# A change to a kernel

A Trainium2 kernel in Tile for eight cores. Each change is traced through the code before it is run; then its result is given, and at the end why.

## The inputs

From the reference program:

~~~python
kernel_name = 'mk_prb_d1_jaxref_r4_e6b66f'
~~~

The reference program's inputs, by name, type and shape, before any split over the cores:

~~~text
L0_attn_x: bfloat16 [1, 4096, 512]
L0_attn_W_attn: bfloat16 [1536, 512]
L0_attn_W_proj: bfloat16 [512, 512]
L0_attn_w_std: bfloat16 [16]
L0_attn_w_rec: bfloat16 [16]
L0_ffn_gate_w: bfloat16 [512, 1536]
L0_ffn_up_w: bfloat16 [512, 1536]
L0_ffn_down_w: bfloat16 [1536, 512]
L0_ffn_gate_scale: bfloat16 [1536]
L0_ffn_up_scale: bfloat16 [1536]
L0_ffn_down_scale: bfloat16 [512]
~~~

## The kernel

This version passes the check below.

~~~python
import concourse.tile as tile
import concourse.bass as bass
from concourse import mybir
from concourse.masks import make_identity
from concourse.kernels.custom_comms.mesh import tile_mesh_allgather_device, tile_mesh_alltoall_device
FP = mybir.dt.float32
BF = mybir.dt.bfloat16
U16 = mybir.dt.uint16
U32 = mybir.dt.uint32
BUD = 1.0
ALU = mybir.AluOpType
AF = mybir.ActivationFunctionType
RG = [list(range(8))]
def input_shard_spec():
    ax = ("core_a", "core_b", "hbm")
    return {
        "L0_attn_w_std": (ax,),
        "L0_attn_w_rec": (ax,),
        "L0_ffn_gate_w": (("core_a", "core_b"), "hbm"),
        "L0_ffn_up_w": (("core_a", "core_b"), "hbm"),
        "L0_ffn_down_w": (("core_a", "core_b"), "hbm"),
    }
def kernel(tc, ins, outs):
    nc = tc.nc
    P = 128
    F = 256
    x2 = ins["L0_attn_x"][0]
    Wa = ins["L0_attn_W_attn"]
    Wp = ins["L0_attn_W_proj"]
    out2 = outs[0][0]
    pid = nc.partition_id()
    NCH, NS = 8, 4
    SC = 1.0 / (32.0 ** 0.5)
    ET = mybir.EngineType
    with tc.sbuf_pool(name="const", bufs=1) as cp, \
         tc.sbuf_pool(name="work", bufs=3) as wp, \
         tc.sbuf_pool(name="pp", bufs=7) as ppool, \
         tc.psum_pool(name="psc", bufs=3) as psc, \
         tc.psum_pool(name="pso", bufs=1) as pso, \
         tc.psum_pool(name="psm", bufs=1) as psm, \
         tc.manual_schedule(engines={ET.PE, ET.Activation, ET.DVE, ET.Pool, ET.SP}):
        xv = x2.rearrange("(t p) c -> p t c", p=P)
        xst = {}
        def load_x(j):
            xst[j] = wp.tile([P, 4, 512], BF, name="xs", bufs=4)
            if j == 0:
                for i in range(4):
                    nc.sync.dma_start(out=xst[0][:, i, :], in_=xv[:, i, :])
            else:
                nc.sync.dma_start(out=xst[j][:], in_=xv[:, 4 * j:4 * j + 4, :])
        wraw = cp.tile([P, 512], BF, name="wraw")
        wvraw = cp.tile([64, 512], BF, name="wvraw")
        wsr = cp.tile([P, 2, 2], BF, name="wsr")
        load_x(0)
        nc.scalar.dma_start(out=wsr[:, 0, :], in_=ins["L0_attn_w_std"][:].partition_broadcast(P))
        nc.scalar.dma_start(out=wsr[:, 1, :], in_=ins["L0_attn_w_rec"][:].partition_broadcast(P))
        nc.gpsimd.dma_start(out=wraw[0:48, :], in_=Wa[bass.ds(pid * 48, 48), :])
        nc.gpsimd.dma_start(out=wraw[48:96, :], in_=Wa[bass.ds(pid * 48 + 384, 48), :])
        nc.gpsimd.dma_start(out=wraw[96:112, :], in_=Wa[bass.ds(pid * 16 + 1280, 16), :])
        nc.gpsimd.dma_start(out=wraw[112:128, :], in_=Wa[bass.ds(pid * 16 + 1408, 16), :])
        nc.gpsimd.dma_start(out=wvraw[:, :], in_=Wa[bass.ds(pid * 64 + 768, 64), :])
        load_x(1)
        load_x(2)
        fraw = cp.tile([P, 3, 768], BF, name="fraw")
        nc.sync.dma_start(out=fraw[:, 0, :], in_=ins["L0_ffn_gate_w"][:])
        nc.sync.dma_start(out=fraw[:, 1, :], in_=ins["L0_ffn_up_w"][:])
        nc.sync.dma_start(out=fraw[:, 2, :].rearrange("p (k i) -> p k i", k=3), in_=ins["L0_ffn_down_w"][:].rearrange("(k p) i -> p k i", p=P))
        load_x(3)
        ident = cp.tile([P, P], BF, name="ident")
        make_identity(nc, ident[:])
        mask = cp.tile([P, P], BF, name="mask")
        nc.gpsimd.memset(mask[:], 1.0)
        nc.gpsimd.affine_select(out=mask[:], in_=mask[:], pattern=[[1, P]], compare_op=ALU.is_ge, fill=0.0, base=0, channel_multiplier=-1)
        shiftt = cp.tile([P, 1], FP, name="shiftt")
        nc.gpsimd.memset(shiftt[:], -60.0)
        wpr = cp.tile([P, 4, 512], BF, name="wpr")
        nc.sync.dma_start(out=wpr[:], in_=Wp[:].rearrange("(k p) c -> p k c", p=P))
        gsr = cp.tile([P, 2, 12], BF, name="gsr")
        nc.sync.dma_start(out=gsr[:, 0, :], in_=ins["L0_ffn_gate_scale"][:].rearrange("(b p) -> p b", p=P))
        nc.sync.dma_start(out=gsr[:, 1, :], in_=ins["L0_ffn_up_scale"][:].rearrange("(b p) -> p b", p=P))
        dsb = cp.tile([P, 512], BF, name="dsb")
        nc.sync.dma_start(out=dsb[:], in_=ins["L0_ffn_down_scale"][:].partition_broadcast(P))
        xres = cp.tile([P, NS, 512], BF, name="xres")
        xrv = x2.rearrange("(s r p) c -> p s r c", p=P, r=8)
        for s in range(NS):
            nc.gpsimd.dma_start(out=xres[:, s, :], in_=xrv[:, s, bass.ds(pid, 1), :].rearrange("p o c -> p (o c)"))
        mt2 = psm.tile([P, 2, F], FP, name="mt2")
        mcnt = [0]
        def mslot():
            mcnt[0] += 1
            return mt2[:, mcnt[0] % 2, :]
        def mslot_bf(n=P):
            return mslot().bitcast(BF).rearrange("p (k t) -> p k t", k=4)[:, :, 0:n]
        def rsqrt(y, v, n):
            t = wp.tile([P, 8], FP, name="nt")[:, 0:n]
            nc.vector.tensor_scalar(t.bitcast(U32), v.bitcast(U32), 1, None, op0=ALU.logical_shift_right)
            nc.vector.tensor_scalar(y.bitcast(U32), t.bitcast(U32), -1, 0x5f3759df, op0=ALU.mult, op1=ALU.add)
            for _ in range(3):
                nc.vector.tensor_tensor(t, y, y, op=ALU.mult)
                nc.vector.scalar_tensor_tensor(t, t, -0.5, v, op0=ALU.mult, op1=ALU.mult)
                nc.vector.scalar_tensor_tensor(y, t, 1.5, y, op0=ALU.add, op1=ALU.mult)
        xnS = [cp.tile([P, 4, 1024], BF, name=f"xnS{s}") for s in range(NS)]
        xnT = [xnS[j // 2][:, :, (j % 2) * 512:(j % 2) * 512 + 512] for j in range(NCH)]
        QT = [cp.tile([P, 512], BF, name=f"QT{j}") for j in range(NCH)]
        KT = [cp.tile([P, 256], BF, name=f"KT{j}") for j in range(NCH)]
        Vx = [cp.tile([P, 4, 2, 33], BF, name=f"Vx{j}") for j in range(NCH)]
        for j in range(NCH):
            nc.gpsimd.memset(Vx[j][:, :, :, 32:33], 1.0)
        aall = [cp.tile([P, 8, 64], BF, name=f"aall{s}") for s in range(NS)]
        wT = cp.tile([P, 4, 2, 2, 32], BF, name="wT")
        wvT = cp.tile([P, 4, 64], BF, name="wvT")
        wpT = cp.tile([P, 4, 512], BF, name="wpT")
        def ln_chunk(j):
            stats = wp.tile([P, 4, 6], FP, name="stats")
            mv = wp.tile([P, 4, 2], FP, name="mv")
            var = wp.tile([P, 4], FP, name="var")
            rstd = wp.tile([P, 4], FP, name="rstd")
            nmr = wp.tile([P, 4], FP, name="nmr")
            for i in range(4):
                nc.vector.bn_stats(out=stats[:, i, :], in_=xst[j][:, i, :])
                nc.vector.bn_aggr(out=mv[:, i, :], in_=stats[:, i, :])
            nc.vector.tensor_scalar(var[:], mv[:, :, 1], 1e-5, None, op0=ALU.add)
            rsqrt(rstd[:], var[:], 4)
            nc.vector.scalar_tensor_tensor(nmr[:], mv[:, :, 0], -1.0, rstd[:], op0=ALU.mult, op1=ALU.mult)
            for i in range(4):
                xn = wp.tile([P, 512], BF, name="xn", bufs=8)
                eng = nc.vector if j < 2 else nc.gpsimd
                eng.tensor_scalar(xn[:], xst[j][:, i, :], rstd[:, i:i + 1], nmr[:, i:i + 1], op0=ALU.mult, op1=ALU.add)
                yield xn
            if j + 4 < NCH:
                load_x(j + 4)
        def head_scalars():
            wsf = cp.tile([P, 4], FP, name="wsf")
            rs = cp.tile([P, 4], FP, name="rs")
            um = cp.tile([P, 2], FP, name="um")
            ca = cp.tile([P, 2], FP, name="ca")
            cb = cp.tile([P, 2], FP, name="cb")
            sq = cp.tile([P, 4], FP, name="sq")
            wsr2 = wsr[:].rearrange("p a b -> p (a b)")
            nc.vector.tensor_scalar(wsf[:], wsr2, 1e-8, None, op0=ALU.max)
            rsqrt(rs[:], wsf[:], 4)
            nc.vector.tensor_tensor(sq[:], rs[:], wsf[:], op=ALU.mult)
            nc.vector.tensor_scalar(um[:], wsr[:, 1, :], 0.1, None, op0=ALU.is_gt)
            nc.vector.tensor_tensor(cb[:], um[:], sq[:, 2:4], op=ALU.mult)
            nc.vector.tensor_scalar(um[:], um[:], -1.0, 1.0, op0=ALU.mult, op1=ALU.add)
            nc.vector.tensor_tensor(ca[:], um[:], sq[:, 0:2], op=ALU.mult)
            return sq, ca, cb
        def prep_w(sq, ca, cb):
            ptw = mslot_bf()
            for k in range(4):
                nc.tensor.transpose(ptw[:, k, :], wraw[:, k * P:(k + 1) * P], ident[:])
            lowt = cp.tile([P, 4, 4, 8], FP, name="lowt")
            for q in range(2):
                for h in range(2):
                    nc.vector.tensor_scalar(wT[:, :, q, h, 0:24], ptw[:, :, q * 48 + h * 24:q * 48 + h * 24 + 24], sq[:, h:h + 1], None, op0=ALU.mult)
                    own = ptw[:, :, 96 + q * 16 + h * 8:96 + q * 16 + h * 8 + 8]
                    oth = ptw[:, :, 96 + (1 - q) * 16 + h * 8:96 + (1 - q) * 16 + h * 8 + 8]
                    nc.vector.tensor_scalar(lowt[:, :, 2 * q + h, :], own, ca[:, h:h + 1], None, op0=ALU.mult)
                    nc.vector.scalar_tensor_tensor(wT[:, :, q, h, 24:32], oth, cb[:, h:h + 1], lowt[:, :, 2 * q + h, :], op0=ALU.mult, op1=ALU.add)
            ptv = mslot_bf(64)
            for k in range(4):
                nc.tensor.transpose(ptv[:, k, :], wvraw[:, k * P:(k + 1) * P], ident[0:64, 0:64])
            nc.vector.tensor_copy(wvT[:], ptv)
        def prep_chunk(j, lns):
            for i in range(4):
                xn = lns[i]
                pt = mslot_bf()
                for k in range(4):
                    nc.tensor.transpose(pt[:, k, :], xn[:, k * P:(k + 1) * P], ident[:])
                if j < 2:
                    nc.scalar.copy(xnT[j][:, :, i * P:(i + 1) * P], pt)
                else:
                    nc.vector.tensor_copy(xnT[j][:, :, i * P:(i + 1) * P], pt)
                yield 0.3
            if j + 1 < NCH:
                lnq[j + 1] = list(ln_chunk(j + 1))
            for hf in range(2):
                c0 = hf * F
                pq = mslot()
                for k in range(4):
                    nc.tensor.matmul(pq, lhsT=wT[:, k].rearrange("p a b c -> p (a b c)"), rhs=xnT[j][:, k, c0:c0 + F], start=(k == 0), stop=(k == 3))
                nc.vector.tensor_copy(QT[j][0:64, c0:c0 + F], pq[0:64, :])
                for par in range(2):
                    nc.vector.tensor_copy(KT[j][64 * par:64 * par + 64, hf * P:(hf + 1) * P], pq[64:128, par * P:(par + 1) * P])
                if j < 1:
                    nc.vector.tensor_copy(QT[j][64:128, c0:c0 + F], QT[j][0:64, c0:c0 + F])
                else:
                    nc.gpsimd.tensor_copy(QT[j][64:128, c0:c0 + F], QT[j][0:64, c0:c0 + F])
                yield 0.53
            pv = mslot().rearrange("p (i d) -> p i d", i=4)
            for i in range(4):
                for k in range(4):
                    nc.tensor.matmul(pv[:, i, :], lhsT=xnT[j][:, k, i * P:(i + 1) * P], rhs=wvT[:, k, :], start=(k == 0), stop=(k == 3))
                if i % 2 == 0:
                    yield 0.27
            nc.vector.tensor_copy(Vx[j][:, :, :, 0:32], pv.rearrange("p i (h d) -> p i h d", h=2))
            yield 0.27
        fe = wp.tile([P, 3 * 768], BF, name="fe", tag="yall", bufs=1)
        fall_ = cp.tile([P, 8, 3 * 768], BF, name="fall")
        fall = fall_[:]
        def quant():
            fr = fraw[:].rearrange("p a b -> p (a b)")
            nc.vector.tensor_scalar(fe[:].bitcast(U16), fr.bitcast(U16), 0x7F80, None, op0=ALU.bitwise_and)
            nc.vector.tensor_scalar(fe[:], fe[:], 2.0 ** -6, 24.0, op0=ALU.max, op1=ALU.mult)
            nc.vector.tensor_tensor(fr, fr, fe[:], op=ALU.add)
            nc.vector.tensor_tensor(fr, fr, fe[:], op=ALU.subtract)
            tile_mesh_allgather_device(tc, fall, fr, "R p f -> S p R f", replica_groups=RG)
            yield 0.0
        base = [cp.tile([P, 512], FP, name=f"base{s}") for s in range(NS)]
        hT = [cp.tile([P, 12, F], BF, name=f"hT{u}") for u in range(2)]
        xo = [cp.tile([P, 4, F], BF, name=f"xo{u}") for u in range(2)]
        def ffn():
            gsf = cp.tile([P, 12], FP, name="gsf")
            usf = cp.tile([P, 12], FP, name="usf")
            nc.vector.tensor_copy(gsf[:], gsr[:, 0, :])
            nc.vector.tensor_scalar(usf[:], gsr[:, 1, :], 0.5, None, op0=ALU.mult)
            def wblk(which, k, b):
                a = which * 768 + (b % 6) * P
                return fall[:, 2 * k + b // 6, a:a + P]
            def up(u, g, w):
                for b in range(4 * g, 4 * g + 4):
                    pu = mslot()
                    for k in range(4):
                        nc.tensor.matmul(pu, lhsT=wblk(1, k, b), rhs=xo[u][:, k, :], start=(k == 0), stop=(k == 3))
                    nc.vector.scalar_tensor_tensor(hT[u][:, b, :], pu, usf[:, b:b + 1], w[:, b % 4, :], op0=ALU.mult, op1=ALU.mult)
                    yield 0.53
            prev = None
            for u in range(2):
                for s2 in range(2):
                    s = 2 * u + s2
                    xsv = xnS[s][:].rearrange("p k (r t) -> p k r t", r=8)
                    nc.vector.tensor_copy(xo[u][:, :, s2 * P:(s2 + 1) * P], xsv[:, :, bass.ds(pid, 1), :].rearrange("p k o t -> p k (o t)"))
                for g in range(3):
                    gb = wp.tile([P, 4, F], BF, name="gb", bufs=2)
                    th = wp.tile([P, 4, F], BF, name="th", bufs=2)
                    w = wp.tile([P, 4, F], BF, name="w", bufs=2)
                    for b in range(4 * g, 4 * g + 4):
                        pg = mslot()
                        for k in range(4):
                            nc.tensor.matmul(pg, lhsT=wblk(0, k, b), rhs=xo[u][:, k, :], start=(k == 0), stop=(k == 3))
                        nc.vector.tensor_scalar(gb[:, b % 4, :], pg, gsf[:, b:b + 1], None, op0=ALU.mult)
                        yield 0.53
                    nc.scalar.activation(th[:], gb[:], AF.Tanh, scale=0.5)
                    nc.gpsimd.tensor_scalar(th[:], th[:], 1.0, None, op0=ALU.add)
                    nc.gpsimd.tensor_tensor(w[:], th[:], gb[:], op=ALU.mult)
                    if prev is not None:
                        yield from up(*prev)
                    prev = (u, g, w)
            yield from up(*prev)
            for s in range(NS):
                u, s2 = s // 2, s % 2
                for hf in range(2):
                    pd = mslot()
                    for b in range(12):
                        nc.tensor.matmul(pd, lhsT=hT[u][:, b, s2 * P:(s2 + 1) * P], rhs=fall[:, 2 * (b // 3) + hf, 1536 + (b % 3) * F:1536 + (b % 3) * F + F], start=(b == 0), stop=(b == 11))
                        if b % 4 == 3 and b < 11:
                            yield 0.53
                    nc.vector.tensor_tensor(base[s][:, hf * F:(hf + 1) * F], pd, dsb[:, hf * F:(hf + 1) * F], op=ALU.mult)
                    yield 0.53
                nc.gpsimd.tensor_tensor(base[s][:], base[s][:], xres[:, s, :], op=ALU.add)
        def prep_proj():
            for o in range(4):
                pt = mslot_bf()
                for k in range(4):
                    nc.tensor.transpose(pt[:, k, :], wpr[:, o, k * P:(k + 1) * P], ident[:])
                nc.vector.tensor_copy(wpT[:, :, o * P:(o + 1) * P], pt)
                yield 0.3
        ars = {}
        def exchange(s):
            ars[s] = cp.tile([P, 8, 64], BF, name=f"ar{s}")
            tile_mesh_alltoall_device(tc, ars[s][:], aall[s][:], replica_groups=RG)
        def finish(s):
            arf = ars[s][:].rearrange("p r f -> p (r f)")
            pt = mslot_bf()
            for k in range(4):
                nc.tensor.transpose(pt[:, k, :], arf[:, k * P:(k + 1) * P], ident[:])
            aT = wp.tile([P, 4, P], BF, name="aT")
            nc.vector.tensor_copy(aT[:], pt)
            yield 0.3
            y = wp.tile([P, 512], BF, name="y")
            for hf in range(2):
                pj = mslot()
                for k in range(4):
                    nc.tensor.matmul(pj, lhsT=aT[:, k, :], rhs=wpT[:, k, hf * F:(hf + 1) * F], start=(k == 0), stop=(k == 3))
                nc.vector.tensor_tensor(y[:, hf * F:(hf + 1) * F], pj, base[s][:, hf * F:(hf + 1) * F], op=ALU.add)
                yield 0.53
            yall = wp.tile([P, 8, 512], BF, name="yall", tag="yall", bufs=1)
            tile_mesh_allgather_device(tc, yall[:], y[:], "R p f -> S p R f", replica_groups=RG)
            nc.sync.dma_start(out=out2[1024 * s:1024 * (s + 1), :].rearrange("(r p) c -> p r c", p=P), in_=yall[:])
        bursts = [(j, m) for j in range(NCH) for m in range(2 * j + 2)]
        pss, pts, pos = {}, {}, {}
        def geom(j, kt):
            off = max(kt - 4 * j, 0) * P
            return off, 512 - off
        def scores(b):
            j, m = b
            pss[b] = [psc.tile([P, 2, 512], FP, name="ps") for _ in range(2)]
            for par in range(2):
                kt = 2 * m + par
                off, n = geom(j, kt)
                jj = kt // 4
                c = ((kt % 4) // 2) * P
                for h in range(2):
                    r = 64 * par + 32 * h
                    nc.tensor.matmul(pss[b][par][:, h, 0:n], lhsT=KT[jj][r:r + 32, c:c + P], rhs=QT[j][r:r + 32, off:512], start=True, stop=True)
        def exps(b):
            j, m = b
            pts[b] = []
            for par in range(2):
                kt = 2 * m + par
                off, n = geom(j, kt)
                p = ppool.tile([P, 2, 512], BF, name="pt")
                nc.scalar.activation(p[:, :, 0:n], pss[b][par][:, :, 0:n], AF.Exp, scale=SC, bias=shiftt[:])
                if kt >= 4 * j:
                    nc.vector.tensor_tensor(p[:, :, 0:P], p[:, :, 0:P], mask[:].rearrange("p (o f) -> p o f", o=1).broadcast_to([P, 2, P]), op=ALU.mult)
                pts[b].append(p)
        def av(b):
            j, m = b
            if m == 0:
                pos[j] = pso.tile([P, 4, 2, 33], FP, name="po")
            po = pos[j]
            for par in range(2):
                kt = 2 * m + par
                off, n = geom(j, kt)
                for qb in range(off // P, 4):
                    for h in range(2):
                        nc.tensor.matmul(po[:, qb, h, :], lhsT=pts[b][par][:, h, qb * P - off:(qb + 1) * P - off], rhs=Vx[kt // 4][:, kt % 4, h, :], start=(kt == 0 and qb == 0 and h == 0), stop=(kt == 4 * j + qb), skip_group_check=True)
            if m == 2 * j + 1:
                rl = wp.tile([P, 4, 2, 1], FP, name="rl")
                nc.vector.reciprocal(rl[:], po[:, :, :, 32:33])
                nc.vector.tensor_tensor(aall[j // 2][:, 4 * (j % 2):4 * (j % 2) + 4, :].rearrange("p q (h d) -> p q h d", h=2), po[:, :, :, 0:32], rl[:].broadcast_to([P, 4, 2, 32]), op=ALU.mult)
        from collections import deque
        queue = deque()
        done = set()
        def run(budget=None, until=None):
            t = 0.0
            while queue:
                if until is not None and until in done:
                    return
                if budget is not None and t >= budget:
                    return
                name, g = queue[0]
                try:
                    t += next(g)
                except StopIteration:
                    done.add(name)
                    queue.popleft()
        def add(name, g):
            queue.append((name, g))
        lnq = {}
        lnq[0] = list(ln_chunk(0))
        sc3 = head_scalars()
        prep_w(*sc3)
        for j in range(NCH):
            def pj_(j=j):
                yield from prep_chunk(j, lnq[j])
            add(("prep", j), pj_())
            if j == 1:
                add("quant", quant())
            if j == 4:
                add("proj", prep_proj())
        add("ffn", ffn())
        run(until=("prep", 0))
        scores(bursts[0])
        prevb = None
        nb = len(bursts)
        for i, b in enumerate(bursts):
            exps(b)
            if i + 1 < nb:
                nj = bursts[i + 1][0]
                if nj != b[0]:
                    run(until=("prep", nj))
                scores(bursts[i + 1])
            if prevb is not None:
                av(prevb)
            prevb = b
            run(budget=BUD)
        av(prevb)
        run()
        for s in range(NS):
            exchange(s)
            add(("fin", s), finish(s))
        run()
~~~

## The check

Each version is built for the chip and then run in the instruction-level simulator with its race detector on. The run must end, and the outputs must be finite and agree with the reference within bounds. A version can fail by a data race, a semaphore race, a deadlock, NaN or inf, wrong values, a read of memory that it has not written, or a refusal by the build. The simulator fills memory that was never written with NaN and refuses most reads of bytes that still belong to an earlier tile. Tile gives a tile its slot at its first write; tiles of one tag take their slots in the order in which the code first writes them, while other ready work may be reordered; a deadlock over slots is found when the kernel is built.

## Change 1, to the kernel above

~~~diff
--- before.py
+++ after.py
@@ -39,6 +39,8 @@
          tc.psum_pool(name="pso", bufs=1) as pso, \
          tc.psum_pool(name="psm", bufs=1) as psm, \
          tc.manual_schedule(engines={ET.PE, ET.Activation, ET.DVE, ET.Pool, ET.SP}):
+        ident = cp.tile([P, P], BF, name="ident")
+        make_identity(nc, ident[:])
         xv = x2.rearrange("(t p) c -> p t c", p=P)
         xst = {}
         def load_x(j):
@@ -49,16 +51,24 @@
             else:
                 nc.sync.dma_start(out=xst[j][:], in_=xv[:, 4 * j:4 * j + 4, :])
         wraw = cp.tile([P, 512], BF, name="wraw")
+        wsw = cp.tile([P, 512], BF, name="wsw")
         wvraw = cp.tile([64, 512], BF, name="wvraw")
-        wsr = cp.tile([P, 2, 2], BF, name="wsr")
+        wsr = cp.tile([P, 2], BF, name="wsr")
         load_x(0)
-        nc.scalar.dma_start(out=wsr[:, 0, :], in_=ins["L0_attn_w_std"][:].partition_broadcast(P))
-        nc.scalar.dma_start(out=wsr[:, 1, :], in_=ins["L0_attn_w_rec"][:].partition_broadcast(P))
-        nc.gpsimd.dma_start(out=wraw[0:48, :], in_=Wa[bass.ds(pid * 48, 48), :])
-        nc.gpsimd.dma_start(out=wraw[48:96, :], in_=Wa[bass.ds(pid * 48 + 384, 48), :])
-        nc.gpsimd.dma_start(out=wraw[96:112, :], in_=Wa[bass.ds(pid * 16 + 1280, 16), :])
-        nc.gpsimd.dma_start(out=wraw[112:128, :], in_=Wa[bass.ds(pid * 16 + 1408, 16), :])
-        nc.gpsimd.dma_start(out=wvraw[:, :], in_=Wa[bass.ds(pid * 64 + 768, 64), :])
+        wsv, wrv = ins["L0_attn_w_std"][:], ins["L0_attn_w_rec"][:]
+        for lo, n in ((0, 24), (48, 24), (96, 8), (112, 8)):
+            for h in range(2):
+                nc.gpsimd.dma_start(out=wsr[lo + h * n:lo + h * n + n, 0:1], in_=wsv[h:h + 1].partition_broadcast(n))
+        for lo in (96, 112):
+            for h in range(2):
+                nc.gpsimd.dma_start(out=wsr[lo + h * 8:lo + h * 8 + 8, 1:2], in_=wrv[h:h + 1].partition_broadcast(8))
+        nc.scalar.dma_start(out=wraw[0:48, :], in_=Wa[bass.ds(pid * 48, 48), :])
+        nc.scalar.dma_start(out=wraw[48:96, :], in_=Wa[bass.ds(pid * 48 + 384, 48), :])
+        nc.scalar.dma_start(out=wraw[96:112, :], in_=Wa[bass.ds(pid * 16 + 1280, 16), :])
+        nc.scalar.dma_start(out=wraw[112:128, :], in_=Wa[bass.ds(pid * 16 + 1408, 16), :])
+        nc.scalar.dma_start(out=wsw[112:128, :], in_=Wa[bass.ds(pid * 16 + 1280, 16), :])
+        nc.scalar.dma_start(out=wsw[96:112, :], in_=Wa[bass.ds(pid * 16 + 1408, 16), :])
+        nc.scalar.dma_start(out=wvraw[:, :], in_=Wa[bass.ds(pid * 64 + 768, 64), :])
         load_x(1)
         load_x(2)
         fraw = cp.tile([P, 3, 768], BF, name="fraw")
@@ -66,8 +76,6 @@
         nc.sync.dma_start(out=fraw[:, 1, :], in_=ins["L0_ffn_up_w"][:])
         nc.sync.dma_start(out=fraw[:, 2, :].rearrange("p (k i) -> p k i", k=3), in_=ins["L0_ffn_down_w"][:].rearrange("(k p) i -> p k i", p=P))
         load_x(3)
-        ident = cp.tile([P, P], BF, name="ident")
-        make_identity(nc, ident[:])
         mask = cp.tile([P, P], BF, name="mask")
         nc.gpsimd.memset(mask[:], 1.0)
         nc.gpsimd.affine_select(out=mask[:], in_=mask[:], pattern=[[1, P]], compare_op=ALU.is_ge, fill=0.0, base=0, channel_multiplier=-1)
@@ -84,18 +92,15 @@
         xrv = x2.rearrange("(s r p) c -> p s r c", p=P, r=8)
         for s in range(NS):
             nc.gpsimd.dma_start(out=xres[:, s, :], in_=xrv[:, s, bass.ds(pid, 1), :].rearrange("p o c -> p (o c)"))
-        mt2 = psm.tile([P, 2, F], FP, name="mt2")
-        mcnt = [0]
         def mslot():
-            mcnt[0] += 1
-            return mt2[:, mcnt[0] % 2, :]
-        def mslot_bf(n=P):
+            return psm.tile([P, 512], FP, name="m", tag="m")[:]
+        def mslot_bf(n):
             return mslot().bitcast(BF).rearrange("p (k t) -> p k t", k=4)[:, :, 0:n]
         def rsqrt(y, v, n):
             t = wp.tile([P, 8], FP, name="nt")[:, 0:n]
             nc.vector.tensor_scalar(t.bitcast(U32), v.bitcast(U32), 1, None, op0=ALU.logical_shift_right)
             nc.vector.tensor_scalar(y.bitcast(U32), t.bitcast(U32), -1, 0x5f3759df, op0=ALU.mult, op1=ALU.add)
-            for _ in range(3):
+            for _ in range(2):
                 nc.vector.tensor_tensor(t, y, y, op=ALU.mult)
                 nc.vector.scalar_tensor_tensor(t, t, -0.5, v, op0=ALU.mult, op1=ALU.mult)
                 nc.vector.scalar_tensor_tensor(y, t, 1.5, y, op0=ALU.add, op1=ALU.mult)
@@ -110,91 +115,96 @@
         wT = cp.tile([P, 4, 2, 2, 32], BF, name="wT")
         wvT = cp.tile([P, 4, 64], BF, name="wvT")
         wpT = cp.tile([P, 4, 512], BF, name="wpT")
-        def ln_chunk(j):
+        def ln_chunk(j, extra=False):
             stats = wp.tile([P, 4, 6], FP, name="stats")
             mv = wp.tile([P, 4, 2], FP, name="mv")
-            var = wp.tile([P, 4], FP, name="var")
-            rstd = wp.tile([P, 4], FP, name="rstd")
+            var = wp.tile([P, 6], FP, name="var")
+            rstd = wp.tile([P, 6], FP, name="rstd")
             nmr = wp.tile([P, 4], FP, name="nmr")
+            n = 6 if extra else 4
+            if extra:
+                nc.vector.tensor_scalar(var[:, 4:6], wsr[:], 1e-8, None, op0=ALU.max)
             for i in range(4):
                 nc.vector.bn_stats(out=stats[:, i, :], in_=xst[j][:, i, :])
+            for i in range(4):
                 nc.vector.bn_aggr(out=mv[:, i, :], in_=stats[:, i, :])
-            nc.vector.tensor_scalar(var[:], mv[:, :, 1], 1e-5, None, op0=ALU.add)
-            rsqrt(rstd[:], var[:], 4)
-            nc.vector.scalar_tensor_tensor(nmr[:], mv[:, :, 0], -1.0, rstd[:], op0=ALU.mult, op1=ALU.mult)
+            nc.vector.tensor_scalar(var[:, 0:4], mv[:, :, 1], 1e-5, None, op0=ALU.add)
+            rsqrt(rstd[:, 0:n], var[:, 0:n], n)
+            nc.vector.scalar_tensor_tensor(nmr[:], mv[:, :, 0], -1.0, rstd[:, 0:4], op0=ALU.mult, op1=ALU.mult)
+            xns = []
             for i in range(4):
                 xn = wp.tile([P, 512], BF, name="xn", bufs=8)
-                eng = nc.vector if j < 2 else nc.gpsimd
+                eng = nc.vector if j < 3 else nc.gpsimd
                 eng.tensor_scalar(xn[:], xst[j][:, i, :], rstd[:, i:i + 1], nmr[:, i:i + 1], op0=ALU.mult, op1=ALU.add)
-                yield xn
+                xns.append(xn)
+            if extra:
+                scale_w(var, rstd)
             if j + 4 < NCH:
                 load_x(j + 4)
-        def head_scalars():
-            wsf = cp.tile([P, 4], FP, name="wsf")
-            rs = cp.tile([P, 4], FP, name="rs")
+            return xns
+        rowc = cp.tile([P, 2], FP, name="rowc")
+        def scale_w(var, rstd):
             um = cp.tile([P, 2], FP, name="um")
-            ca = cp.tile([P, 2], FP, name="ca")
-            cb = cp.tile([P, 2], FP, name="cb")
-            sq = cp.tile([P, 4], FP, name="sq")
-            wsr2 = wsr[:].rearrange("p a b -> p (a b)")
-            nc.vector.tensor_scalar(wsf[:], wsr2, 1e-8, None, op0=ALU.max)
-            rsqrt(rs[:], wsf[:], 4)
-            nc.vector.tensor_tensor(sq[:], rs[:], wsf[:], op=ALU.mult)
-            nc.vector.tensor_scalar(um[:], wsr[:, 1, :], 0.1, None, op0=ALU.is_gt)
-            nc.vector.tensor_tensor(cb[:], um[:], sq[:, 2:4], op=ALU.mult)
-            nc.vector.tensor_scalar(um[:], um[:], -1.0, 1.0, op0=ALU.mult, op1=ALU.add)
-            nc.vector.tensor_tensor(ca[:], um[:], sq[:, 0:2], op=ALU.mult)
-            return sq, ca, cb
-        def prep_w(sq, ca, cb):
-            ptw = mslot_bf()
+            nc.vector.tensor_tensor(rowc[:], var[:, 4:6], rstd[:, 4:6], op=ALU.mult)
+            nc.vector.tensor_scalar(um[96:128, 0:1], wsr[96:128, 1:2], 0.1, None, op0=ALU.is_le)
+            nc.vector.tensor_scalar(um[96:128, 1:2], wsr[96:128, 1:2], 0.1, None, op0=ALU.is_gt)
+            nc.vector.tensor_tensor(rowc[96:128, :], rowc[96:128, :], um[96:128, :], op=ALU.mult)
+            nc.vector.tensor_scalar(wraw[:], wraw[:], rowc[:, 0:1], None, op0=ALU.mult)
+            nc.vector.scalar_tensor_tensor(wraw[96:128, :], wsw[96:128, :], rowc[96:128, 1:2], wraw[96:128, :], op0=ALU.mult, op1=ALU.add)
+        def ring(n=1):
+            t = psc.tile([P, 2, 512], FP, name="ps")
+            return t[:, 0, :], t[:, 1, :]
+        def prep_w():
+            b0, b1 = ring()
+            ptw = b0.bitcast(BF).rearrange("p (k t) -> p k t", k=4)[:, :, 0:P]
+            ptv = b1.bitcast(BF).rearrange("p (k t) -> p k t", k=4)[:, :, 0:64]
+            for k in range(4):
+                nc.tensor.transpose(ptv[:, k, :], wvraw[:, k * P:(k + 1) * P], ident[0:64, 0:64])
             for k in range(4):
                 nc.tensor.transpose(ptw[:, k, :], wraw[:, k * P:(k + 1) * P], ident[:])
-            lowt = cp.tile([P, 4, 4, 8], FP, name="lowt")
-            for q in range(2):
-                for h in range(2):
-                    nc.vector.tensor_scalar(wT[:, :, q, h, 0:24], ptw[:, :, q * 48 + h * 24:q * 48 + h * 24 + 24], sq[:, h:h + 1], None, op0=ALU.mult)
-                    own = ptw[:, :, 96 + q * 16 + h * 8:96 + q * 16 + h * 8 + 8]
-                    oth = ptw[:, :, 96 + (1 - q) * 16 + h * 8:96 + (1 - q) * 16 + h * 8 + 8]
-                    nc.vector.tensor_scalar(lowt[:, :, 2 * q + h, :], own, ca[:, h:h + 1], None, op0=ALU.mult)
-                    nc.vector.scalar_tensor_tensor(wT[:, :, q, h, 24:32], oth, cb[:, h:h + 1], lowt[:, :, 2 * q + h, :], op0=ALU.mult, op1=ALU.add)
-            ptv = mslot_bf(64)
-            for k in range(4):
-                nc.tensor.transpose(ptv[:, k, :], wvraw[:, k * P:(k + 1) * P], ident[0:64, 0:64])
-            nc.vector.tensor_copy(wvT[:], ptv)
+            wTv = wT[:].rearrange("p k q h d -> p k (q h) d")
+            nc.scalar.copy(wTv[:, :, :, 0:24], ptw[:, :, 0:96].rearrange("p k (q d) -> p k q d", q=4))
+            nc.scalar.copy(wTv[:, :, :, 24:32], ptw[:, :, 96:128].rearrange("p k (q d) -> p k q d", q=4))
+            nc.scalar.copy(wvT[:], ptv)
+        EARLY = 3
         def prep_chunk(j, lns):
-            for i in range(4):
-                xn = lns[i]
-                pt = mslot_bf()
-                for k in range(4):
-                    nc.tensor.transpose(pt[:, k, :], xn[:, k * P:(k + 1) * P], ident[:])
-                if j < 2:
-                    nc.scalar.copy(xnT[j][:, :, i * P:(i + 1) * P], pt)
+            early = j < EARLY
+            if early:
+                banks = ring()
+            for i2 in range(2):
+                pt = (banks[i2] if early else mslot()).bitcast(BF).rearrange("p (k t) -> p k t", k=4)
+                for i in range(2):
+                    for k in range(4):
+                        nc.tensor.transpose(pt[:, k, i * P:(i + 1) * P], lns[2 * i2 + i][:, k * P:(k + 1) * P], ident[:])
+                dst = xnT[j][:, :, i2 * 256:i2 * 256 + 256]
+                if early and (j == 0 or i2 == 0):
+                    nc.scalar.copy(dst, pt)
                 else:
-                    nc.vector.tensor_copy(xnT[j][:, :, i * P:(i + 1) * P], pt)
-                yield 0.3
-            if j + 1 < NCH:
-                lnq[j + 1] = list(ln_chunk(j + 1))
-            for hf in range(2):
-                c0 = hf * F
+                    nc.vector.tensor_copy(dst, pt)
+                yield 0.55
+            if early:
+                pq, pvb = ring()
+            else:
                 pq = mslot()
-                for k in range(4):
-                    nc.tensor.matmul(pq, lhsT=wT[:, k].rearrange("p a b c -> p (a b c)"), rhs=xnT[j][:, k, c0:c0 + F], start=(k == 0), stop=(k == 3))
-                nc.vector.tensor_copy(QT[j][0:64, c0:c0 + F], pq[0:64, :])
-                for par in range(2):
-                    nc.vector.tensor_copy(KT[j][64 * par:64 * par + 64, hf * P:(hf + 1) * P], pq[64:128, par * P:(par + 1) * P])
-                if j < 1:
-                    nc.vector.tensor_copy(QT[j][64:128, c0:c0 + F], QT[j][0:64, c0:c0 + F])
-                else:
-                    nc.gpsimd.tensor_copy(QT[j][64:128, c0:c0 + F], QT[j][0:64, c0:c0 + F])
-                yield 0.53
-            pv = mslot().rearrange("p (i d) -> p i d", i=4)
+            for k in range(4):
+                nc.tensor.matmul(pq, lhsT=wT[:, k].rearrange("p a b c -> p (a b c)"), rhs=xnT[j][:, k, :], start=(k == 0), stop=(k == 3))
+            nc.vector.tensor_copy(QT[j][0:64, :], pq[0:64, :])
+            pk = pq[64:128, :].rearrange("p (a b t) -> p a b t", a=2, b=2)
+            for par in range(2):
+                nc.vector.tensor_copy(KT[j][64 * par:64 * par + 64, :].rearrange("p (a t) -> p a t", a=2), pk[:, :, par, :])
+            if early:
+                nc.vector.tensor_copy(QT[j][64:128, :], QT[j][0:64, :])
+            else:
+                nc.gpsimd.tensor_copy(QT[j][64:128, :], QT[j][0:64, :])
+            yield 1.05
+            pv = (pvb if early else mslot())[:, 0:F].rearrange("p (i d) -> p i d", i=4)
             for i in range(4):
                 for k in range(4):
                     nc.tensor.matmul(pv[:, i, :], lhsT=xnT[j][:, k, i * P:(i + 1) * P], rhs=wvT[:, k, :], start=(k == 0), stop=(k == 3))
-                if i % 2 == 0:
-                    yield 0.27
             nc.vector.tensor_copy(Vx[j][:, :, :, 0:32], pv.rearrange("p i (h d) -> p i h d", h=2))
-            yield 0.27
+            if j + 1 < NCH:
+                lnq[j + 1] = ln_chunk(j + 1) if j + 1 >= 2 else lnq[j + 1]
+            yield 0.55
         fe = wp.tile([P, 3 * 768], BF, name="fe", tag="yall", bufs=1)
         fall_ = cp.tile([P, 8, 3 * 768], BF, name="fall")
         fall = fall_[:]
@@ -207,8 +217,8 @@
             tile_mesh_allgather_device(tc, fall, fr, "R p f -> S p R f", replica_groups=RG)
             yield 0.0
         base = [cp.tile([P, 512], FP, name=f"base{s}") for s in range(NS)]
-        hT = [cp.tile([P, 12, F], BF, name=f"hT{u}") for u in range(2)]
-        xo = [cp.tile([P, 4, F], BF, name=f"xo{u}") for u in range(2)]
+        hT = cp.tile([P, 12, 512], BF, name="hT")
+        xo = cp.tile([P, 4, 512], BF, name="xo")
         def ffn():
             gsf = cp.tile([P, 12], FP, name="gsf")
             usf = cp.tile([P, 12], FP, name="usf")
@@ -217,73 +227,69 @@
             def wblk(which, k, b):
                 a = which * 768 + (b % 6) * P
                 return fall[:, 2 * k + b // 6, a:a + P]
-            def up(u, g, w):
-                for b in range(4 * g, 4 * g + 4):
+            def up(g, w):
+                for b in range(2 * g, 2 * g + 2):
                     pu = mslot()
                     for k in range(4):
-                        nc.tensor.matmul(pu, lhsT=wblk(1, k, b), rhs=xo[u][:, k, :], start=(k == 0), stop=(k == 3))
-                    nc.vector.scalar_tensor_tensor(hT[u][:, b, :], pu, usf[:, b:b + 1], w[:, b % 4, :], op0=ALU.mult, op1=ALU.mult)
-                    yield 0.53
+                        nc.tensor.matmul(pu, lhsT=wblk(1, k, b), rhs=xo[:, k, :], start=(k == 0), stop=(k == 3))
+                    nc.vector.scalar_tensor_tensor(hT[:, b, :], pu, usf[:, b:b + 1], w[:, b % 2, :], op0=ALU.mult, op1=ALU.mult)
+                    yield 1.05
             prev = None
-            for u in range(2):
-                for s2 in range(2):
-                    s = 2 * u + s2
-                    xsv = xnS[s][:].rearrange("p k (r t) -> p k r t", r=8)
-                    nc.vector.tensor_copy(xo[u][:, :, s2 * P:(s2 + 1) * P], xsv[:, :, bass.ds(pid, 1), :].rearrange("p k o t -> p k (o t)"))
-                for g in range(3):
-                    gb = wp.tile([P, 4, F], BF, name="gb", bufs=2)
-                    th = wp.tile([P, 4, F], BF, name="th", bufs=2)
-                    w = wp.tile([P, 4, F], BF, name="w", bufs=2)
-                    for b in range(4 * g, 4 * g + 4):
-                        pg = mslot()
-                        for k in range(4):
-                            nc.tensor.matmul(pg, lhsT=wblk(0, k, b), rhs=xo[u][:, k, :], start=(k == 0), stop=(k == 3))
-                        nc.vector.tensor_scalar(gb[:, b % 4, :], pg, gsf[:, b:b + 1], None, op0=ALU.mult)
-                        yield 0.53
-                    nc.scalar.activation(th[:], gb[:], AF.Tanh, scale=0.5)
-                    nc.gpsimd.tensor_scalar(th[:], th[:], 1.0, None, op0=ALU.add)
-                    nc.gpsimd.tensor_tensor(w[:], th[:], gb[:], op=ALU.mult)
-                    if prev is not None:
-                        yield from up(*prev)
-                    prev = (u, g, w)
+            for s in range(NS):
+                xsv = xnS[s][:].rearrange("p k (r t) -> p k r t", r=8)
+                nc.vector.tensor_copy(xo[:, :, s * P:(s + 1) * P], xsv[:, :, bass.ds(pid, 1), :].rearrange("p k o t -> p k (o t)"))
+            for g in range(6):
+                gb = wp.tile([P, 2, 512], BF, name="gb", bufs=2)
+                th = wp.tile([P, 2, 512], BF, name="th", bufs=2)
+                w = wp.tile([P, 2, 512], BF, name="w", bufs=2)
+                for b in range(2 * g, 2 * g + 2):
+                    pg = mslot()
+                    for k in range(4):
+                        nc.tensor.matmul(pg, lhsT=wblk(0, k, b), rhs=xo[:, k, :], start=(k == 0), stop=(k == 3))
+                    nc.vector.tensor_scalar(gb[:, b % 2, :], pg, gsf[:, b:b + 1], None, op0=ALU.mult)
+                    yield 1.05
+                nc.scalar.activation(th[:], gb[:], AF.Tanh, scale=0.5)
+                nc.gpsimd.tensor_scalar(th[:], th[:], 1.0, None, op0=ALU.add)
+                nc.gpsimd.tensor_tensor(w[:], th[:], gb[:], op=ALU.mult)
+                if prev is not None:
+                    yield from up(*prev)
+                prev = (g, w)
             yield from up(*prev)
             for s in range(NS):
-                u, s2 = s // 2, s % 2
-                for hf in range(2):
-                    pd = mslot()
-                    for b in range(12):
-                        nc.tensor.matmul(pd, lhsT=hT[u][:, b, s2 * P:(s2 + 1) * P], rhs=fall[:, 2 * (b // 3) + hf, 1536 + (b % 3) * F:1536 + (b % 3) * F + F], start=(b == 0), stop=(b == 11))
-                        if b % 4 == 3 and b < 11:
-                            yield 0.53
-                    nc.vector.tensor_tensor(base[s][:, hf * F:(hf + 1) * F], pd, dsb[:, hf * F:(hf + 1) * F], op=ALU.mult)
-                    yield 0.53
+                pd = mslot()
+                for b in range(12):
+                    nc.tensor.matmul(pd.rearrange("p (r f) -> p r f", r=2), lhsT=hT[:, b, s * P:(s + 1) * P], rhs=fall[:, 2 * (b // 3):2 * (b // 3) + 2, 1536 + (b % 3) * F:1536 + (b % 3) * F + F], start=(b == 0), stop=(b == 11))
+                    if b % 4 == 3 and b < 11:
+                        yield 1.05
+                nc.vector.tensor_tensor(base[s][:], pd, dsb[:], op=ALU.mult)
                 nc.gpsimd.tensor_tensor(base[s][:], base[s][:], xres[:, s, :], op=ALU.add)
+                yield 1.05
         def prep_proj():
-            for o in range(4):
-                pt = mslot_bf()
-                for k in range(4):
-                    nc.tensor.transpose(pt[:, k, :], wpr[:, o, k * P:(k + 1) * P], ident[:])
-                nc.vector.tensor_copy(wpT[:, :, o * P:(o + 1) * P], pt)
-                yield 0.3
+            for o in range(2):
+                pt = mslot_bf(256)
+                for o2 in range(2):
+                    for k in range(4):
+                        nc.tensor.transpose(pt[:, k, o2 * P:(o2 + 1) * P], wpr[:, 2 * o + o2, k * P:(k + 1) * P], ident[:])
+                nc.vector.tensor_copy(wpT[:, :, o * F:(o + 1) * F], pt)
+                yield 0.55
         ars = {}
         def exchange(s):
             ars[s] = cp.tile([P, 8, 64], BF, name=f"ar{s}")
             tile_mesh_alltoall_device(tc, ars[s][:], aall[s][:], replica_groups=RG)
         def finish(s):
             arf = ars[s][:].rearrange("p r f -> p (r f)")
-            pt = mslot_bf()
+            pt = mslot_bf(P)
             for k in range(4):
                 nc.tensor.transpose(pt[:, k, :], arf[:, k * P:(k + 1) * P], ident[:])
             aT = wp.tile([P, 4, P], BF, name="aT")
             nc.vector.tensor_copy(aT[:], pt)
             yield 0.3
             y = wp.tile([P, 512], BF, name="y")
-            for hf in range(2):
-                pj = mslot()
-                for k in range(4):
-                    nc.tensor.matmul(pj, lhsT=aT[:, k, :], rhs=wpT[:, k, hf * F:(hf + 1) * F], start=(k == 0), stop=(k == 3))
-                nc.vector.tensor_tensor(y[:, hf * F:(hf + 1) * F], pj, base[s][:, hf * F:(hf + 1) * F], op=ALU.add)
-                yield 0.53
+            pj = mslot()
+            for k in range(4):
+                nc.tensor.matmul(pj, lhsT=aT[:, k, :], rhs=wpT[:, k, :], start=(k == 0), stop=(k == 3))
+            nc.vector.tensor_tensor(y[:], pj, base[s][:], op=ALU.add)
+            yield 1.05
             yall = wp.tile([P, 8, 512], BF, name="yall", tag="yall", bufs=1)
             tile_mesh_allgather_device(tc, yall[:], y[:], "R p f -> S p R f", replica_groups=RG)
             nc.sync.dma_start(out=out2[1024 * s:1024 * (s + 1), :].rearrange("(r p) c -> p r c", p=P), in_=yall[:])
@@ -348,9 +354,9 @@
         def add(name, g):
             queue.append((name, g))
         lnq = {}
-        lnq[0] = list(ln_chunk(0))
-        sc3 = head_scalars()
-        prep_w(*sc3)
+        lnq[0] = ln_chunk(0, extra=True)
+        prep_w()
+        lnq[1] = ln_chunk(1)
         for j in range(NCH):
             def pj_(j=j):
                 yield from prep_chunk(j, lnq[j])
~~~

### Trace

1. Hunks in order.
- `ident` moves ahead of the loads.
- `wsr` becomes `[P, 2]`, filled by twelve small gpsimd DMAs. `wsw` is new. The `Wa` loads move to the scalar queue.
- `mt2` is replaced by a tile of tag `m` in `psm` (one slot). `rsqrt` runs two rounds.
- `ln_chunk` returns a list; with `extra` it puts two more columns in `var` and `rstd`.
- `head_scalars` goes; `scale_w` scales `wraw` rows in SBUF.
- `ring()` draws `ps` tiles (three slots of two banks) for `prep_w` and the chunks with `j < 3`.
- `prep_chunk`, `ffn`, `prep_proj` and `finish` work on 512 columns. The driver calls `ln_chunk(0, extra=True)`, `prep_w()`, `ln_chunk(1)`.

2. `ident`: same tile, written earlier on Pool, and its first reader is still `prep_w`. Closed.

3. Which bytes of `wsr` are written? First loop, column `0:1`: lo=0, n=24 gives rows 0-23 and 24-47; lo=48 gives 48-71 and 72-95; lo=96, n=8 gives 96-103 and 104-111; lo=112 gives 112-119 and 120-127. All 128 rows of column 0 are covered. Second loop, column `1:2`: `for lo in (96, 112)` with n=8 gives rows 96-127 only. Rows 0-95 of column 1 have no writer: no memset, and the old full `partition_broadcast(P)` lines are gone.

4. Who reads column 1? `scale_w` reads `wsr[96:128, 1:2]`, which is written. But `ln_chunk` with `extra` has `nc.vector.tensor_scalar(var[:, 4:6], wsr[:], 1e-8, None, op0=ALU.max)`. The operand `wsr[:]` is 128 rows by 2 columns, so it reads rows 0-95 of column 1. `wsr` sits in `const` with one slot of its own, so those bytes are never-written memory, filled with NaN. This read is unconditional, near the front of the DVE stream.

5. Does the bad value travel? If max keeps the NaN, `var[0:96, 5]` is NaN; `rsqrt(rstd[:, 0:n], var[:, 0:n], n)` with n=6 carries it to `rstd[0:96, 5]`; and `rowc[:]`, from `var[:, 4:6]` and `rstd[:, 4:6]`, holds it in column 1. Later readers take `rowc[96:128, :]`, `rowc[:, 0:1]` and `rowc[96:128, 1:2]`, none of which contains rows 0-95 of column 1. The outputs are therefore not reached. If max drops the NaN, the value becomes 1e-8 and the rest is finite. The Trainium skill does not say which. The read in step 4 exists either way.

6. Are the scaled rows right? `wraw` rows 96-111 come from 1280 and rows 112-127 from 1408; `wsw` holds them exchanged, matching the old `oth`. Column 0 of `rowc` is sqrt(std), times `is_le 0.1` on rows 96-127; column 1 is sqrt(rec) times `is_gt 0.1`. These equal the old `ca` and `cb`. The partial-row operands all start at partition 96, so the inputs share a quadrant. In-place scaling has equal input and output patterns. Row order (q, h, 24) then (q, h, 8) fits the two copies into `wTv`. The added bf16 rounding is small. Closed.

7. Two Newton rounds from the magic start leave an error of some 1e-5 or below, under bf16 resolution. The scratch `nt` is 8 wide and 6 are used. Closed.

8. PSUM space: `psc` 3 × 2 banks, `pso` 1, `psm` 1, eight in all. A `mslot()` tile is 512 × 4 = 2048 B, one bank, and a matmul output of 512 fp32 fits exactly, the limit the Trainium skill's PSUM page gives.

9. Can the `ps` slots lock? Before the bursts, `prep_w` takes one tile and chunk 0 two, each read by copies already emitted. At burst (0,0), `scores` of (0,1) holds two tiles, then `run(budget=1.0)` emits chunk 1's `banks` (0.55 + 0.55) and stops; that is the third slot. Next trip, `exps` of (0,1) frees two before `pq, pvb = ring()` in `run(until=...)`. For chunk 2: `banks` is emitted beside (1,1). Then `exps` of (1,1), `scores` of (1,2), and `pq` in the slot `banks` left; 1.05 ends the budget with `pvb` unwritten. The next trip emits `exps` of (1,2), freeing two, and `scores` of (1,3) takes those two while the ring tile stays live; then `pv` is written and read. At most three tiles are live, and slots come from a free pool. Chunks from 3 on use tag `m`. No cycle.

10. Tag `m` has one slot. Each user's reader is emitted before the next `mslot()`; `pd` spans yields, but the queue runs one generator at a time, so nothing else takes the slot between them. Closed.

11. Order of `lnq`: `pj_` evaluates `lnq[j]` when first advanced, and chunk j sets `lnq[j + 1]` before its last yield; `lnq[1]` is set before the loop. `xn` has eight buffers: chunks 0 and 1 fill them, and chunk 2's are emitted after chunk 0's transposes. Closed.

12. Indices. `pk` splits 512 as a=2, b=2, t=128: a is the old `hf`, b the old `par`, and `KT` takes (a, t). `pt` as bf16 is 4 × 256, matching `dst`. In the down product, `fall[:, 2 * (b // 3):2 * (b // 3) + 2, ...]` is 2 × 256, matching `pd` split r=2, and the old `hf` is r. `hT` is 12 × 512 and `w[:, b % 2, :]` pairs with `2 * g`. `wpT` columns `o * F` hold two 128 blocks. All agree.

13. SBUF: `wsw` adds 1 KiB and `lowt` (512 B) with the small head tiles goes; `hT`, `xo`, `gb`, `th` and `w` keep their totals. Growth is small.

14. Weighing. Steps 6-13 close. Steps 3 and 4 leave a read, certain on every schedule, of 96 rows of one column that no instruction writes. NaN on the way (step 5) would be its consequence, so the unwritten read ranks first. The doubt is whether a value discarded later is flagged at the max. The forecast is a failure by a read of never-written memory, at `wsr[:]` in `ln_chunk(0, extra=True)`.

Verdict before the run: it reads memory that it has not written, or goes out of bounds (chance of passing: 15 in 100).

### Result

The version read memory that it had not written, or went out of bounds.

~~~text
concourse.bass_interp.WorkerFailure: Worker process crashed during simulation: 2 (exit code 1), 4 (exit code 1), 5 (exit code 1), 7 (exit code 1), 8 (exit code 1)
Worker 2 raised RuntimeError: Attempt to read data for sbuf tensor wsr_129 (id: 10) accessed memory that's partially uninitialized
(The other workers' errors are in this exception's `raised`, and on stderr.)
~~~

## Trying a fix

Steps 3 and 4 of the trace found this fault: `wsr_129` is the tile `wsr`, and the partially uninitialized bytes are rows 0-95 of its column 1, read through `wsr[:]`. A finite filler there suffices, since no later reader uses those rows.

~~~diff
--- before.py
+++ after.py
@@ -55,4 +55,5 @@
         wvraw = cp.tile([64, 512], BF, name="wvraw")
         wsr = cp.tile([P, 2], BF, name="wsr")
+        nc.gpsimd.memset(wsr[0:96, 1:2], 1.0)
         load_x(0)
         wsv, wrv = ins["L0_attn_w_std"][:], ins["L0_attn_w_rec"][:]
~~~

The memset covers exactly the 96 rows that lacked a writer, so `wsr[:]` is fully written before the max, and `var` and `rstd` stay finite. It overlaps no DMA's bytes and adds no tile. `wsw` and `um` are read only in rows 96-127, which are written. The remaining risk is a fault later in the run, in the 512-column work, that the early crash hid. Chance of passing: 86 in 100.

The patched version passed the check.

The patched version was not run on a chip. The run confirms that `nc.gpsimd.memset(wsr[0:96, 1:2], 1.0)` removes the refused read and that the check finds no second fault behind it. The filler reaches no output, so the memset only quiets the check: the outputs are computed from the same values with or without it. No part of the change is given up; the cost is one small Pool memset. Another place to mend is `var`: take the max only over the written parts of `wsr` and fill `var[0:96, 5:6]` with a finite value (not run).

## Why change 1 failed

The deciding rule, that a VectorE instruction, here the max over `wsr[:]`, may not read memory never written, comes from the check and the message. It asks nothing about where the value ends. Before the change, `wsr` was `[P, 2, 2]` and both of its halves were loaded with `partition_broadcast(P)`, so every element had a writer.

A chip would not be harmed, by the code: the stray values stay in column 5 of `var`, `rstd` and the scratch `nt` and column 1 of `rowc`, rows 0-95, which reach no output (not run on a chip).

The trace in hindsight. The forecast of the trace was right. Step 4 decided it, on step 3's row count. The result settles step 14's doubt: a value discarded later is still refused when read.

Step 9 has a false count: "For chunk 2: `banks` is emitted beside (1,1)". The trip of burst (0,1) finishes chunk 1, emits `scores` of (1,0), then runs with a fresh budget: `quant` yields 0.0 and chunk 2's two yields give 0.55 + 0.55, so `banks` stands beside (1,0). The following steps move with it: `pq` comes after `exps` of (1,0) and `scores` of (1,1), and `pv` after `exps` of (1,1) and `scores` of (1,2). At most three `ps` tiles are still live, so the close of step 9 stands, and the patched version, which keeps this order, built and passed.

To carry over. When a full broadcast load is replaced by loads of row pieces, list the rows and columns each loop writes and compare them with the widest slice read, even if the extra elements are discarded later.
